# A change to a kernel

A Trainium2 kernel in raw Bass. Each change is traced through the code before it is run; then its result is given, and at the end why.

## The inputs

From the reference program:

~~~python
kernel_name = 'mk_cond_seq_d2_seqx_r4_3ef755'
~~~

The reference program's inputs, by name, type and shape:

~~~text
x: float32 [16, 256, 256]
itok_B_6_14: int32 [16]
itok_B_34_63: int32 [16]
fside_Bx16xSxS_0: float32 [16, 16, 256, 256]
mask_Bx1xSxS_bk0: bool [16, 1, 256, 256]
L0_cond_ln_g: float32 [256]
L0_cond_ln_b: float32 [256]
L0_cond_subj_emb: float32 [32, 64]
L0_cond_hyp_w1: float32 [64, 128]
L0_cond_hyp_b1: float32 [128]
L0_cond_hyp_w2: float32 [128, 128]
L0_cond_hyp_b2: float32 [128]
L0_cond_sty_w1: float32 [128, 64]
L0_cond_sty_b1: float32 [64]
L0_cond_sty_w2: float32 [64, 512]
L0_cond_sty_b2: float32 [512]
L0_cond_router_w: float32 [256, 8]
L0_cond_exp_w1: float32 [8, 256, 1024]
L0_cond_exp_b1: float32 [8, 1024]
L0_cond_exp_w2: float32 [8, 1024, 256]
L0_cond_exp_b2: float32 [8, 256]
L1_cond_W_ada: float32 [256, 512]
L1_cond_b_ada: float32 [512]
L1_cond_Wq: float32 [256, 256]
L1_cond_bq: float32 [256]
L1_cond_Wk: float32 [256, 256]
L1_cond_bk: float32 [256]
L1_cond_Wv: float32 [256, 256]
L1_cond_bv: float32 [256]
L1_cond_Wo: float32 [256, 256]
L1_cond_bo: float32 [256]
L1_cond_W1: float32 [256, 1024]
L1_cond_b1: float32 [1024]
L1_cond_W2: float32 [1024, 256]
L1_cond_b2: float32 [256]
L1_cond_g2: float32 [256]
L1_cond_beta2: float32 [256]
~~~

## The kernel

This version passes the check below. Parts that the changes do not touch are left out, as marked.

~~~python
from contextlib import ExitStack
import numpy as np
import concourse.bass as bass
from concourse import mybir
F32 = mybir.dt.float32
F32R = mybir.dt.float32r
I32 = mybir.dt.int32
U32 = mybir.dt.uint32
U8 = mybir.dt.uint8
ALU = mybir.AluOpType
ACT = mybir.ActivationFunctionType
X = mybir.AxisListType.X
P = 128
B, T, D = 16, 256, 256
J = T // P
C = D // P
# ... lines 17 to 32 left out
    def __init__(self, eng, sem, base=0):
        self.eng, self.sem, self.at = eng, sem, base
# ... lines 35 to 43 left out
def wait_alone(eng, sem, value):
    if isinstance(value, int):
# ... lines 46 to 50 left out
def wait_free(eng, sem, value, alone=False):
    if isinstance(value, int):
        if value > 0:
            eng.wait_ge(sem, value)
    elif alone:
        wait_alone(eng, sem, value)
    else:
        eng.wait_ge(sem, value)
def exists(n):
    return not isinstance(n, int) or 0 <= n < B
# ... lines 61 to 73 left out
def condition_and_route(nc, ctx, io, keep):
    sems = {}
    def sem(name):
        if name not in sems:
            sems[name] = ctx.enter_context(nc.semaphore(name))
        return sems[name]
# ... lines 80 to 220 left out
        for par in range(2):
# ... lines 222 to 360 left out
    def _(pe):
# ... lines 362 to 401 left out
        def turn_in(tile):
            t = tile.t
            pe.wait_ge(sem(f"tile_in{tile.par}"), 16 * (tile.before + 1))
            if isinstance(t, int) and t == 0:
# ... lines 406 to 648 left out
        self.par = offset % 2
        self.before = UNROLL // 2 * round_ + offset // 2
    def ahead(self, n):
        return Tile(self.round, self.offset + n)
def a_tile(t):
    return not isinstance(t, int) or 0 <= t < TILES
# ... lines 655 to 691 left out
        last = pe.matmul(ps_a[:, m * B:(m + 1) * B], w["sty_w2"][:, m * P:(m + 1) * P], w["a3"][:, :], start=True, stop=True)
# ... lines 693 to 737 left out
        last = dve.tensor_scalar(w["angle"][:, i, :], w["q"][:], vec[:, FREQ:FREQ + 1], None, ALU.mult)
    s.then(last)
    for i in range(2):
        last = dve.tensor_scalar(w["turns"][:, i, :], w["angle"][:, i, :], 1.0 / (2 * np.pi), 0.25 * i, ALU.mult, ALU.add)
# ... lines 742 to 746 left out
        last = dve.tensor_scalar(beta[:, c, :], ps_a[:, (C + c) * B:(C + c + 1) * B], vec[:, STY_B2 + C + c:STY_B2 + C + c + 1], None, ALU.add)
# ... lines 748 to 785 left out
def transformer(nc, ctx, io, keep):
    sems = {}
    def sem(name):
        if name not in sems:
            sems[name] = ctx.enter_context(nc.semaphore(name))
        return sems[name]
# ... lines 792 to 802 left out
    wq, wk, wv, wo = [sb(n, [P, C, D]) for n in ("wq", "wk", "wv", "wo")]
# ... lines 804 to 815 left out
    xmT = sb("xmT", [P, C, T])
# ... lines 817 to 844 left out
    ps_out, ps_k, ps_q = [bank(n) for n in ("ps_out", "ps_k", "ps_q")]
    ps_up = [ps_q, ps_k]
    ps_down = [ps_out, ps_q]
# ... lines 848 to 872 left out
    def _(sp):
# ... lines 874 to 884 left out
        def keep_rows(n, par):
            sp.wait_ge(sem("xmT_ready"), C * (n + 1))
            wait_free(sp, sem("wo_done"), n - 1, alone=True)
            sp.dma_start(xmT_kept[par][:], xmT[:]).then_inc(sem("xm_kept"), 16)
# ... lines 889 to 894 left out
                    sp.dma_start(io[name].rearrange("(m p) t -> p m t", p=P), part[name][:].bitcast(F32)).then_inc(sem("split_sent"), 16)
        def bring_stacks(n, par):
            sp.wait_ge(sem("split_sent"), 64 * n)
            if isinstance(n, int) and n < 2:
                sp.wait_ge(sem("q_zeroed1"), 1)
            if at_least(n, 2):
                sp.wait_ge(sem("scores_done"), H * (n - 1))
            for term in range(len(PASS_ROWS)):
                for i in range(2):
                    for which in ("q", "k"):
                        dst, src = stack_rows(which, term, i, par)
                        sp.dma_start(dst, src).then_inc(sem("stack_in"), 16)
        def step(n, par):
            starting = isinstance(n, int) and n < 0
            if exists(n + 2):
                load_x(n + 2)
            if exists(n + 1):
                load_mask(n + 1)
            if exists(n):
                load_bias(n, RING)
                load_bias(n, RING + 1)
            if exists(n - 2):
                sp.wait_ge(sem("result_ready"), n - 1)
                sp.dma_start(out_rows[bass.ds(n - 2, 1)].rearrange("b p j d -> p (b j) d"), result[:]).then_inc(sem("out_sent"), 16)
            if exists(n + 1):
                if starting:
                    load_bias(n + 1, 0)
                keep_rows(n + 1, 1 - par)
                if starting:
                    first_stack(sp, "q")
                    for c in range(1, RING):
                        load_bias(n + 1, c)
                else:
                    send_parts(n + 1)
            if exists(n):
                load_bias(n, RING + 2)
            if exists(n + 1) and not starting:
                bring_stacks(n + 1, 1 - par)
            if exists(n):
                load_bias(n, RING + 3)
            if exists(n + 1) and not starting:
                for c in range(RING):
                    load_bias(n + 1, c)
        entries(sp, step)
        sp.wait_ge(sem("out_sent"), 16 * B)
    @block.gpsimd
    def _(pool):
        pool.memset(minus_half[:], -0.5).then_inc(sem("half_set2"), 1)
        pool.wait_ge(sem("half_set2"), 1)
        def rsqrt(out, var, ready, done, n):
            pool.wait_ge(sem(ready), n + 1)
            pool.tensor_tensor(out[:], var[:, :, 1], minus_half[:], ALU.pow).then_inc(sem(done), 1)
        def gather(n):
            wait_free(pool, sem("src_read"), n)
            wait_free(pool, sem("xmT_ready"), C * n)
            pool.tensor_copy(gate_now[:], gates[:, bass.ds(n, 1), :, :].rearrange("p b k j -> p (b k j)")).then_inc(sem("entry_cols"), 1)
            pool.tensor_copy(mod_now[:, 0, :], scale[:, :, bass.ds(n, 1)].rearrange("p c b -> p (c b)")).then_inc(sem("entry_cols"), 1)
            pool.tensor_copy(mod_now[:, 1, :], shift[:, :, bass.ds(n, 1)].rearrange("p c b -> p (c b)")).then_inc(sem("entry_cols"), 1)
            pool.tensor_copy(row_now[:], out_row[:, bass.ds(n, 1), :].rearrange("p b q -> p (b q)")).then_inc(sem("entry_cols"), 1)
            wait_alone(pool, sem("entry_cols"), 4 * (n + 1))
            for q in range(K * J):
                pool.indirect_dma_start(picked_rows[:, q, :], None, io["expert_out"],
                                        bass.IndirectOffsetOnAxis(ap=row_now[:, q:q + 1], axis=0),
                                        bounds_check=TILES * TOK - 1, oob_is_err=False).then_inc(sem("rows_in"), 16)
        def lower_gelu(n, pair):
            wait_alone(pool, sem("act_upper"), 4 * n + pair + 1)
            at = 2 * pair % 4
            pool.tensor_tensor(act_part["lo"][:, 2 * pair:2 * pair + 2, :], up_f[:, at:at + 2, :],
                               act_part["hi"][:, 2 * pair:2 * pair + 2, :].bitcast(F32), ALU.subtract).then_inc(sem("act_split"), 1)
        def take_mask(n, par):
            wait_alone(pool, sem("mask_in"), 16 * (n + 1))
            if at_least(n, 2):
                wait_alone(pool, sem("scores_done"), H * (n - 1))
            pool.tensor_scalar(mask_f[par][:], mask[:].bitcast(U8), 1.0, None, ALU.mult).then_inc(sem("mask_taken"), 1)
        def prepare_sum(n):
            pool.wait_ge(sem("x3_ready"), n + 1)
            wait_free(pool, sem("out_sent"), 16 * n)
            pool.tensor_tensor(x3b[:], x3[:], spread(b2[:], [P, J, D], 1), ALU.add).then_inc(sem("x3b_ready"), 1)
        def step(n, par):
            if exists(n + 2):
# ... lines 975 to 980 stand in the diff
            if exists(n - 1):
                for pair in range(4):
                    lower_gelu(n - 1, pair)
            if exists(n + 2):
                rsqrt(rstd, mv, "var_ready", "rstd_ready", n + 2)
        entries(pool, step)
    @block.scalar
    def _(act):
        for dst, name in ((wq, "wq"), (wk, "wk"), (wv, "wv")):
            act.dma_start(dst[:], io[name]).then_inc(sem("qkv_in"), 16)
        act.dma_start(bv[:], io["rows"][0].partition_broadcast(P)).then_inc(sem("qkv_in"), 16)
        act.activation(q_stack[1][:].bitcast(F32R), spread(const[:, ONES:ONES + 1], [P, H, T], 1), ACT.Copy, scale=0.0).then_inc(sem("q_zeroed1"), 1)
        def load_layer():
            for c, dst in enumerate(raw):
                act.dma_start(dst, io["ff_w1"][:, c, :]).then_inc(sem("fold_in"), 16)
            for i, dst in enumerate(b1_row):
                act.dma_start(dst, io["ff_b1"][i * 512:(i + 1) * 512].partition_broadcast(P)).then_inc(sem("fold_in"), 16)
            for i, dst in enumerate((bo, b2)):
                act.dma_start(dst[:], io["rows"][1 + i].partition_broadcast(P)).then_inc(sem("layer_in"), 16)
            act.dma_start(wo[:], io["wo"]).then_inc(sem("layer_in"), 16)
        def load_w2():
            act.wait_ge(sem("w1_lower"), C)
            for i, dst in enumerate(raw):
                act.dma_start(dst, io["ff_w2"][:, 4 * i:4 * i + 4, :].rearrange("p f d -> p (f d)")).then_inc(sem("w2_in"), 16)
        def exponentials(n, h, par):
            act.wait_ge(sem("neg_ready"), J * (H * n + h + 1))
            for j in range(J):
                act.activation(head_rows(h, j), head_rows(h, j), ACT.Exp, scale=-1.0,
                               bias=neg_max[par][:, h, j:j + 1], accum_out=total[par][:, h, j:j + 1]).then_inc(sem("p_ready"), 1)
        def take_probT(n, h):
            act.wait_ge(sem("p_turned"), H * n + h + 1)
            wait_free(act, sem("pv_done"), GROUPS * n + h // GROUP - 1)
            act.activation(probT[:, h % (2 * GROUP), :, :], halves(ps_p[h % 2][:, :]), ACT.Copy).then_inc(sem("pT_scalar"), 1)
# ... lines 1014 to 1020 stand in the diff
                               scale=mod_now[:, 0, c:c + 1]).then_inc(sem("xmT_ready"), 1)
        def upper(n, which, bank, shift_by):
            act.wait_ge(sem(f"{which}_done"), n + 1)
            if isinstance(n, int) and n == 1:
                act.wait_ge(sem(f"{which}_sent"), 32)
            elif at_least(n, 2):
                act.wait_ge(sem("split_sent"), 64 * (n - 1))
            for m in range(C):
                act.activation(part[f"{which}_hi"][:, m, :], bank[:, m * T:(m + 1) * T], ACT.Identity,
                               bias=shift_by[:, m:m + 1]).then_inc(sem(f"{which}_split"), 1)
        def take_ctx(n, g):
            act.wait_ge(sem("pv_done"), GROUPS * n + (g + 1) * (GROUPS // 2))
            wait_free(act, sem("wo_done"), n)
            act.activation(ctxT[:, g, :], ps_ctx[:, g * T:(g + 1) * T], ACT.Copy).then_inc(sem("ctx_taken"), 1)
        def take_hT(n):
            act.wait_ge(sem("h_turned"), n + 1)
            wait_free(act, sem("ff1_done"), 4 * n)
            act.activation(hT_part["hi"][:], halves(ps_k[:, :]), ACT.Identity, bias=1.0).then_inc(sem("hT_upper"), 1)
        def tanh(n, pair):
            act.wait_ge(sem("ff1_done"), 4 * n + pair + 1)
            wait_free(act, sem("gelu_ready"), 4 * n + pair - 1)
            at = 2 * pair % 4
            act.activation(tanh_f[:, at:at + 2, :], halves(ps_up[pair % 2][:, :]), ACT.Tanh, scale=0.851).then_inc(sem("tanh2_ready"), 1)
        def upper_gelu(n, pair):
            act.wait_ge(sem("gelu_ready"), 4 * n + pair + 1)
            wait_free(act, sem("ff2_done"), n)
            at = 2 * pair % 4
            act.activation(act_part["hi"][:, 2 * pair:2 * pair + 2, :], up_f[:, at:at + 2, :], ACT.Copy).then_inc(sem("act_upper"), 1)
        def step(n, par):
            starting = isinstance(n, int) and n == -1
            for h in range(H):
                ahead, head = neighbour(n, h, 1)
                if exists(n - 1) and 8 <= h < 12:
                    tanh(n - 1, h - 8)
                if h == 2 and exists(n - 1):
                    take_ctx(n - 1, 1)
                if h == 3 and exists(n + 1):
                    upper(n + 1, "k", ps_k, vec[:, K_B:K_B + C])
                if h == 6 and exists(n - 1):
                    take_hT(n - 1)
                if exists(ahead):
                    exponentials(ahead, head, par if head else 1 - par)
                if h == 1 and exists(n + 1):
                    if starting:
                        act.wait_ge(sem("setup_done"), 1)
                    upper(n + 1, "q", ps_q, q_b)
                if exists(n) and by_scalar(h):
                    take_probT(n, h)
                if isinstance(n, int) and n == 0 and h == 14:
                    load_w2()
                if isinstance(n, int) and n == 1 and h == 8:
                    act.wait_ge(sem("w2_lower"), 2)
                if h == 10 and exists(n):
                    take_ctx(n, 0)
                if exists(n + 2) and h == (7 if starting else 15):
                    modulate(n + 2)
                if starting and h == 6:
                    first_stack(act, "k")
                    load_layer()
                if exists(n - 1) and 8 <= h < 12:
                    upper_gelu(n - 1, h - 8)
        entries(act, step)
    @block.tensor
    def _(pe):
        def scores(n, h, par):
            if h == 0:
                pe.wait_ge(sem("mask_taken"), n + 1)
                wait_alone(pe, sem("stack_in"), 256 * (n + 1))
            wait_free(pe, sem("neg_ready"), J * (H * n + h - 1), alone=True)
            for j in range(J):
                pe.matmul(ps_s[h % 2][:, j * T:(j + 1) * T], minus_ident[:], mask_f[par][:, j, :],
                          start=True, stop=False)
                last = pe.matmul(ps_s[h % 2][:, j * T:(j + 1) * T], q_stack[par][:, h, j * P:(j + 1) * P].bitcast(F32R),
                                 k_stack[par][:, h // 2, :].bitcast(F32R), start=False, stop=True)
            last.then_inc(sem("scores_done"), 1)
        def turn_probs(n, h):
            pe.wait_ge(sem("p_ready"), J * (H * n + h + 1))
            before, head = neighbour(n, h, -2)
            if exists(before):
                wait_probT(pe, before, head)
            for kt in range(J):
                for j in range(J):
                    last = pe.transpose(ps_p[h % 2][:, kt * T + j * P:kt * T + (j + 1) * P], head_rows(h, j)[:, kt * P:(kt + 1) * P], ident)
            last.then_inc(sem("p_turned"), 1)
        def weigh(n, m, par):
            end = GROUP * m + GROUP - 1
            pe.wait_ge(sem("pT_scalar"), (H - len(BY_VECTOR)) * n + taken_by(end, True))
            pe.wait_ge(sem("pT_vector"), len(BY_VECTOR) * n + taken_by(end, False))
            g, side = m // 2, m % 2
            if m == 0:
                pe.wait_ge(sem("v_ready"), J * (n + 1))
            if side == 0:
                wait_free(pe, sem("ctx_taken"), C * n + g)
            for kt in range(J):
                for i in range(GROUP):
                    at = m * V_STEP + i * 32 - side * HD
                    last = pe.matmul(ps_ctx[i * 32:(i + 1) * 32, g * T:(g + 1) * T], v_pad[par][:, kt, at:at + 32],
                                     probT[:, side * GROUP + i, kt, :],
                                     start=(side == 0 and kt == 0), stop=(side == 1 and kt == J - 1))
            last.then_inc(sem("pv_done"), 1)
        def wait_probT(eng, n, h):
            if by_scalar(h):
                eng.wait_ge(sem("pT_scalar"), (H - len(BY_VECTOR)) * n + taken(h))
            else:
                eng.wait_ge(sem("pT_vector"), len(BY_VECTOR) * n + taken(h))
        def turn_inv(n):
            pe.wait_ge(sem("inv_ready"), n + 1)
            wait_free(pe, sem("result_ready"), n)
            for j in range(J):
                last = pe.transpose(ps_out[0:H, j * P:(j + 1) * P], inv[:, j, :], ident)
            last.then_inc(sem("inv_turned"), 1)
        def spread_inv(n):
            wait_alone(pe, sem("invT_ready"), n + 1)
            for m in range(C):
                last = pe.matmul(ps_out[:, m * T:(m + 1) * T], const[0:H, SPREAD + m * P:SPREAD + (m + 1) * P], invT[:, :],
                                 start=True, stop=True)
            last.then_inc(sem("inv_spread"), 1)
        def turn_x(n):
            pe.wait_ge(sem("xn2_ready"), J * (n + 1))
            wait_free(pe, sem("gelu_ready"), 4 * (n - 2))
            for c in range(C):
                for j in range(J):
                    last = pe.transpose(ps_k[:, c * T + j * P:c * T + (j + 1) * P], xn[:, j, c * P:(c + 1) * P], ident)
            last.then_inc(sem("xnT2_done"), 1)
        def output(n, par):
            pe.wait_ge(sem("ctxT_ready"), n + 1)
            pe.wait_ge(sem("xm_kept"), 16 * (n + 1))
            for j in range(J):
                for m in range(C):
                    sums = ps_out[:, j * D + m * P:j * D + (m + 1) * P]
                    for c in range(C):
                        pe.matmul(sums, ctxT[:, c, j * P:(j + 1) * P], wo[:, c, m * P:(m + 1) * P], start=(c == 0), stop=False)
                    last = pe.matmul(sums, xmT_kept[par][:, m, j * P:(j + 1) * P], ident, start=False, stop=True)
            last.then_inc(sem("wo_done"), 1)
        def query_or_key(n, which, w, bank):
            if which == "q":
                pe.wait_ge(sem("xmT_ready"), C * (n + 1))
                wait_free(pe, sem("result_ready"), n - 2)
            for m in range(C):
                for c in range(C):
# ... lines 1161 to 1172 stand in the diff
            if exists(n + 2):
                pe.wait_ge(sem("k_split"), 2 * C * (n + 3))
            for c in range(C):
                for j in range(J):
                    last = pe.transpose(ps_k[:, c * T + j * P:c * T + (j + 1) * P], h_rows[:, j, c * P:(c + 1) * P], ident)
            last.then_inc(sem("h_turned"), 1)
        def feed_up(n, pair):
            if pair == 0:
                pe.wait_ge(sem("hT_upper"), n + 1)
                if exists(n + 2):
                    pe.wait_ge(sem("v_ready"), J * (n + 3))
            elif pair >= 2:
                pe.wait_ge(sem("gelu_ready"), 4 * n + pair - 1)
            for i in range(2):
                f = 2 * pair + i
                sums = ps_up[pair % 2][:, i * T:(i + 1) * T]
                for c in range(C):
                    for a in ("hi", "lo"):
                        pe.matmul(sums, w1[a][:, c, f * P:(f + 1) * P], hT_part["hi"][:, c, :], start=(c == 0 and a == "hi"), stop=False)
                if f == 0:
                    pe.wait_ge(sem("hT_split"), n + 1)
                for c in range(C):
                    last = pe.matmul(sums, w1["hi"][:, c, f * P:(f + 1) * P], hT_part["lo"][:, c, :], start=False, stop=(c == C - 1))
            last.then_inc(sem("ff1_done"), 1)
        def feed_down(n, quarter):
            half, j = quarter // 2, quarter % 2
            pe.wait_ge(sem("act_split"), 4 * n + (4 if half else 2))
            if quarter == 1:
                pe.wait_ge(sem("gelu_ready"), 4 * n + 3)
            for f in range(4 * half, 4 * half + 4):
                for k, (a, b) in enumerate(PASSES):
                    last = pe.matmul(ps_down[j][:, 0:D], act_part[a][:, f, j * P:(j + 1) * P], w2[b][:, f, :],
                                     start=(f == 0 and k == 0), stop=(f == F - 1 and k == 2))
            if quarter == 3:
                last.then_inc(sem("ff2_done"), 1)
        def fold_norm():
            pe.wait_ge(sem("less_gain_ready"), 1)
            pe.wait_ge(sem("k_split"), 2 * C * 2)
            for i in range(2):
                for c in range(C):
                    last = pe.matmul(ps_fold[i][:, :], less_gain[:, c, :], raw[c][:, i * 512:(i + 1) * 512],
                                     start=(c == 0), stop=(c == C - 1))
            last.then_inc(sem("norm_folded"), 1)
        def step(n, par):
            for h in range(H):
                ahead, head = neighbour(n, h, 2)
                if exists(ahead):
                    scores(ahead, head, par if head >= 2 else 1 - par)
                if exists(n):
                    turn_probs(n, h)
                if isinstance(n, int) and n == 0 and h == 8:
                    fold_norm()
                if isinstance(n, int) and n == 0 and h == 15:
                    pe.wait_ge(sem("fold_taken"), 1)
                if isinstance(n, int) and n == 1 and h == 3:
                    pe.wait_ge(sem("layer_in"), 16 * 3)
                if isinstance(n, int) and n == 1 and h == 7:
                    pe.wait_ge(sem("w1_lower"), C)
                if isinstance(n, int) and n == 1 and h == 11:
                    pe.wait_ge(sem("w2_lower"), 2)
                if exists(n - 1):
                    if h == 0:
                        turn_inv(n - 1)
                    if h == 1:
                        spread_inv(n - 1)
                    if h == 3:
                        output(n - 1, 1 - par)
                if exists(n + 1):
                    if isinstance(n, int) and n == -1 and h == 0:
                        pe.wait_ge(sem("setup_done"), 1)
                    if h == 0:
# ... lines 1244 to 1251 stand in the diff
                    if 7 <= h < 11:
                        feed_up(n - 1, h - 7)
                    if 11 <= h < 15:
                        feed_down(n - 1, h - 11)
                if exists(n + 2) and h == (7 if isinstance(n, int) and n == -1 else 15):
                    turn_x(n + 2)
                if h % GROUP == 1:
                    before, head = neighbour(n, h, -GROUP - 1)
                    if exists(before):
                        weigh(before, head // GROUP, par if head < H - GROUP else 1 - par)
        entries(pe, step)
    @block.vector
    def _(dve):
        def chain(name, count, n):
            return Steps(dve, sem(name), count * n)
        def combine_first(n):
            wait_free(dve, sem("xn2_ready"), J * n)
            dve.wait_ge(sem("x2_in"), 16 * (n + 1))
            dve.wait_ge(sem("rows_in"), 16 * K * J * (n + 1))
            dve.wait_ge(sem("entry_cols"), 4 * (n + 1))
            for j in range(J):
                last = dve.scalar_tensor_tensor(src[:, j, :], picked_rows[:, j, :], gate_now[:, j:j + 1], x[:, j, :], ALU.mult, ALU.add)
            last.then_inc(sem("src_started"), 1)
        def combine_second(n):
            dve.wait_ge(sem("src_started"), n + 1)
            for j in range(J):
                last = dve.scalar_tensor_tensor(src[:, j, :], picked_rows[:, J + j, :], gate_now[:, J + j:J + j + 1], src[:, j, :],
                                                ALU.mult, ALU.add)
            last.then_inc(sem("src_read"), 1)
        def input_moments(n):
            s = chain("src_step", 2, n)
            wait_alone(dve, sem("src_read"), n + 1)
            for j in range(J):
                last = dve.bn_stats(stats[:, j, :], src[:, j, :])
            s.then_alone(last)
            for j in range(J):
                last = dve.bn_aggr(mv[:, j, :], stats[:, j, :])
            s.then(last)
            dve.tensor_scalar(mv[:, :, 1], mv[:, :, 1], 1e-5, None, ALU.add).then_inc(sem("var_ready"), 1)
        def normalise(n):
            dve.wait_ge(sem("rstd_ready"), n + 1)
            for j in range(J):
                dve.tensor_scalar(xn[:, j, :], src[:, j, :], mv[:, j, 0:1], rstd[:, j:j + 1],
                                  ALU.subtract, ALU.mult).then_inc(sem("xn2_ready"), 1)
        def minimum(n, h, par):
            wait_alone(dve, sem("scores_done"), H * n + h + 1)
            if h % CHUNK == 0:
                c = h // CHUNK
                wait_alone(dve, sem(f"bias_in{c % RING}"), 16 * (2 * n + c // RING + 1))
            for j in range(J):
                dve.tensor_tensor_reduce(head_rows(h, j), ps_s[h % 2][:, j * T:(j + 1) * T], head_rows(h, j), -1.0, LARGEST,
                                         ALU.add, ALU.min, neg_max[par][:, h, j:j + 1]).then_inc(sem("neg_ready"), 1)
        def take_probT(n, h):
            dve.wait_ge(sem("p_turned"), H * n + h + 1)
            wait_free(dve, sem("pv_done"), GROUPS * n + h // GROUP - 1)
            dve.tensor_copy(probT[:, h % (2 * GROUP), :, :], halves(ps_p[h % 2][:, :])).then_inc(sem("pT_vector"), 1)
        def inverse(n, par):
            s = chain("inv_step", 2, n)
            dve.wait_ge(sem("p_ready"), J * H * (n + 1))
            wait_free(dve, sem("inv_turned"), n)
            s.did(dve.tensor_scalar(undefined[:], neg_max[par][:], 1e10, 0.0, ALU.mult, ALU.mult))
            s.then(dve.reciprocal(inv[:].rearrange("p j h -> p h j"), total[par][:]))
            dve.tensor_tensor(inv[:], inv[:], undefined[:].rearrange("p h j -> p j h"), ALU.add).then_inc(sem("inv_ready"), 1)
        def take_inv(n):
            dve.wait_ge(sem("inv_turned"), n + 1)
            wait_free(dve, sem("inv_spread"), n)
            dve.tensor_copy(invT[:], ps_out[0:H, 0:T]).then_inc(sem("invT_ready"), 1)
        def scale_ctx(n):
            dve.wait_ge(sem("inv_spread"), n + 1)
            dve.wait_ge(sem("ctx_taken"), C * (n + 1))
            dve.tensor_tensor(ctxT[:], ctxT[:], halves(ps_out[:, :]), ALU.mult).then_inc(sem("ctxT_ready"), 1)
        def lower(n, which, bank, shift_by):
            dve.wait_ge(sem(f"{which}_split"), C * (2 * n + 1))
            for m in range(C):
# ... lines 1326 to 1332 stand in the diff
                dve.tensor_tensor(v_pad[par][:, kt, :].rearrange("p (m w) -> p m w", m=GROUPS)[:, :, 0:GROUP * 32]
                                  .rearrange("p m (i w) -> p m i w", i=GROUP)[:, :, :, 0:HD],
                                  ps_q[:, kt * D:(kt + 1) * D].rearrange("p (m i w) -> p m i w", m=GROUPS, w=HD),
                                  bv[:].rearrange("p (m i w) -> p m i w", m=GROUPS, w=HD), ALU.add).then_inc(sem("v_ready"), 1)
        def residual(n):
            dve.wait_ge(sem("wo_done"), n + 1)
            wait_free(dve, sem("h_rows_ready"), J * n)
            wait_free(dve, sem("x3b_ready"), n)
            dve.tensor_tensor(x3[:], halves(ps_out[:, :]), spread(bo[:], [P, J, D], 1), ALU.add).then_inc(sem("x3_ready"), 1)
        def moments(n):
            s = chain("ln2_step", 2, n)
            wait_alone(dve, sem("x3_ready"), n + 1)
            for j in range(J):
                last = dve.bn_stats(stats2[:, j, :], x3[:, j, :])
            s.then_alone(last)
            wait_free(dve, sem("rstd2_ready"), n, alone=True)
            for j in range(J):
                last = dve.bn_aggr(mv2[:, j, :], stats2[:, j, :])
            s.then(last)
            dve.tensor_scalar(mv2[:, :, 1], mv2[:, :, 1], 1e-5, None, ALU.add).then_inc(sem("var2_ready"), 1)
        def normalise2(n):
            dve.wait_ge(sem("rstd2_ready"), n + 1)
            wait_free(dve, sem("h_turned"), n)
            for j in range(J):
                dve.tensor_scalar(h_rows[:, j, :], x3[:, j, :], mv2[:, j, 0:1], rstd2[:, j:j + 1],
                                  ALU.subtract, ALU.mult).then_inc(sem("h_rows_ready"), 1)
        def split_hT(n):
            dve.wait_ge(sem("hT_upper"), n + 1)
            dve.scalar_tensor_tensor(hT_part["lo"][:], halves(ps_k[:, :]), 1.0, hT_part["hi"][:].bitcast(F32),
                                     ALU.add, ALU.subtract).then_inc(sem("hT_split"), 1)
        def gelu(n, pair):
            dve.wait_ge(sem("tanh2_ready"), 4 * n + pair + 1)
            wait_free(dve, sem("act_split"), 4 * n + pair - 1)
            at = 2 * pair % 4
            dve.scalar_tensor_tensor(up_f[:, at:at + 2, :], tanh_f[:, at:at + 2, :], 1.0, halves(ps_up[pair % 2][:, :]),
                                     ALU.add, ALU.mult).then_inc(sem("gelu_ready"), 1)
        def finish(n):
            dve.wait_ge(sem("ff2_done"), n + 1)
            dve.wait_ge(sem("x3b_ready"), n + 1)
            for j in range(J):
                last = dve.tensor_tensor(result[:, j, :], ps_down[j][:, 0:D], x3b[:, j, :], ALU.add)
            last.then_inc(sem("result_ready"), 1)
        def prepare_attention():
            dve.wait_ge(sem("qkv_in"), 16 * 4)
            dve.tensor_scalar(wq[:], wq[:], 1.0 / 4, None, ALU.mult)
            dve.tensor_scalar(minus_ident[:], ident, MASKED, None, ALU.mult)
            dve.tensor_scalar(q_b[:], vec[:, Q_B:Q_B + C], 1.0 / 4, None, ALU.mult).then_inc(sem("setup_done"), 1)
        def prepare_fold():
            dve.wait_ge(sem("fold_in"), 16 * 4)
            for c in range(C):
                last = dve.tensor_scalar(less_gain[:, c, :], const[:, ONES:ONES + P], vec[:, LN2_B + c:LN2_B + c + 1],
                                         vec[:, LN2_G + c:LN2_G + c + 1], ALU.mult, ALU.subtract)
            last.then_inc(sem("less_gain_ready"), 1)
        def fold():
            s = Steps(dve, sem("rest_step"))
            dve.wait_ge(sem("norm_folded"), 1)
            for i, bank in enumerate(ps_fold):
                last = dve.tensor_tensor(b1_row[i], bank[:, :], b1_row[i], ALU.add)
            last.then_inc(sem("fold_taken"), 1)
            dve.wait_ge(sem("fold_taken"), 1)
            for i in range(2):
                last = dve.tensor_scalar(b1_row[i], b1_row[i], 1.0 / D, None, ALU.mult)
            s.then(last)
        def fold_w1(c):
            for i in range(2):
                cols = raw[c][:, i * 512:(i + 1) * 512]
                dve.scalar_tensor_tensor(cols, cols, vec[:, LN2_G + c:LN2_G + c + 1], b1_row[i], ALU.mult, ALU.add
                                         ).then_inc(sem("w1_folded"), 1)
        def split_w1(c):
            dve.wait_ge(sem("w1_folded"), 2 * (c + 1))
            dve.tensor_copy(w1["hi"][:, c, :], raw[c]).then_inc(sem("w1_rounded"), 1)
            dve.wait_ge(sem("w1_rounded"), c + 1)
            dve.tensor_tensor(w1["lo"][:, c, :], raw[c], w1["hi"][:, c, :].bitcast(F32), ALU.subtract).then_inc(sem("w1_lower"), 1)
        def w2_rows(piece, i):
            return w2[piece][:, 4 * i:4 * i + 4, :].rearrange("p f d -> p (f d)")
        def split_w2(i):
            dve.wait_ge(sem("w2_in"), 16 * 2)
            dve.tensor_scalar(w2_rows("hi", i), raw[i], 0.5, None, ALU.mult).then_inc(sem("w2_rounded"), 1)
            dve.wait_ge(sem("w2_rounded"), i + 1)
            dve.scalar_tensor_tensor(w2_rows("lo", i), raw[i], 0.5, w2_rows("hi", i).bitcast(F32), ALU.mult, ALU.subtract
                                     ).then_inc(sem("w2_lower"), 1)
        def split_weights(n, h):
            if n == 0:
                if h == 6:
                    prepare_fold()
                if h == 9:
                    fold()
                if 10 <= h < 12:
                    fold_w1(h - 10)
                if 12 <= h < 14:
                    split_w1(h - 12)
            elif n == 1:
                if 2 <= h < 4:
                    split_w2(h - 2)
        def step(n, par):
            if isinstance(n, int) and n == -1:
                prepare_attention()
            for h in range(H):
                ahead, head = neighbour(n, h, 1)
                if exists(ahead):
                    minimum(ahead, head, par if head else 1 - par)
                if exists(n) and not by_scalar(h):
                    take_probT(n, h)
                if isinstance(n, int):
                    split_weights(n, h)
                if exists(n - 1):
                    if h == 0:
                        take_inv(n - 1)
                    if h == 2:
                        scale_ctx(n - 1)
                    if h == 4:
                        residual(n - 1)
# ... lines 1445 to 1451 stand in the diff
                if exists(n + 1):
                    if h == 1:
# ... lines 1454 to 1463 stand in the diff
                    input_moments(n + 2)
                    normalise(n + 2)
                elif exists(n + 2) and not (isinstance(n, int) and n == -1):
                    if h == 11:
                        combine_first(n + 2)
                    if h == 12:
                        combine_second(n + 2)
                    if h == 13:
                        input_moments(n + 2)
                    if h == 14:
                        normalise(n + 2)
                if h == H - 1:
                    if exists(n):
                        inverse(n, par)
                    if exists(n - 1):
                        finish(n - 1)
        dve.memset(q_stack[0][:], 0.0).then_inc(sem("q_zeroed0"), 1)
        for i in range(2):
            dve.memset(v_pad[i][:], 0.0).then_inc(sem("v_zeroed"), 1)
        entries(dve, step)
def at_least(n, least):
    return not isinstance(n, int) or n >= least
def layers(nc, io):
    with ExitStack() as ctx:
        keep = {
            "const": ctx.enter_context(nc.sbuf_tensor("const", [P, CONSTS], F32)),
            "vec": ctx.enter_context(nc.sbuf_tensor("vec", [P, VECS], F32)),
            "gates": ctx.enter_context(nc.sbuf_tensor("gates", [P, B, K, J], F32)),
            "out_row": ctx.enter_context(nc.sbuf_tensor("out_row", [P, B, K * J], U32)),
            "scale": ctx.enter_context(nc.sbuf_tensor("scale", [P, C, B], F32)),
            "shift": ctx.enter_context(nc.sbuf_tensor("shift", [P, C, B], F32)),
            "xn": ctx.enter_context(nc.sbuf_tensor("xn", [P, J, D], F32)),
            "consts_in": ctx.enter_context(nc.semaphore("consts_in")),
        }
        io["dispatch"] = nc.dram_tensor("dispatch", (E * REGION, D), F32, kind="Internal").ap()
        io["expert_out"] = nc.dram_tensor("expert_out", (TILES * TOK, D), F32, kind="Internal").ap()
        for name in ("q_hi", "q_lo", "k_hi", "k_lo"):
            io[name] = nc.dram_tensor(name + "_rows", (D, T), F32, kind="Internal").ap()
        with ExitStack() as first:
            condition_and_route(nc, first, io, keep)
        with ExitStack() as second:
            transformer(nc, second, io, keep)
def kernel(**inputs):
    import concourse.bacc as bacc
    from concourse.bass_utils import run_bass_kernel_spmd
    given = {k: np.asarray(v) for k, v in inputs.items()}
    def first(name):
        return given["L0_cond_" + name]
    def second(name):
        return given["L1_cond_" + name]
    def columns(v):
        return np.pad(v, (0, -len(v) % P)).reshape(-1, P).T
    def chunks(w):
        return np.ascontiguousarray(w.reshape(-1, P, w.shape[-1]).transpose(1, 0, 2))
    ctx_rows = np.arange(D).reshape(C, 2, GROUP, HD).transpose(0, 2, 1, 3).reshape(D)
    freq = np.exp(np.arange(D // 2, dtype=np.float32) * np.float32(-np.log(10000.0) / (D // 2 - 1))).astype(np.float32)
    const = np.zeros((P, CONSTS), np.float32)
    const[:, IDENT:IDENT + P] = np.eye(P)
    const[:, BELOW:BELOW + P] = np.triu(np.ones((P, P)), 1)
    const[:, ONES:ONES + P] = 1
    const[:, SLOT:SLOT + E] = np.arange(E)
    const[:, TILE_NO:TILE_NO + TILES] = np.arange(TILES)
    const[:, REGION_ROW:REGION_ROW + E] = np.arange(E) * REGION
    const[0:H, SPREAD:SPREAD + D] = np.kron(np.eye(H), np.ones((1, HD)))[:, ctx_rows]
    vec = np.concatenate([columns(first(n)) for n in ("ln_g", "ln_b", "hyp_b1", "hyp_b2", "sty_b1", "sty_b2")]
                         + [columns(second(n)) for n in ("b_ada", "bq", "bk", "b1", "g2", "beta2")]
                         + [columns(freq)], axis=1).astype(np.float32)
    arrays = {
        "x": given["x"].reshape(B * T, D),
        "subject": given["itok_B_6_14"].reshape(B, 1).view(np.uint32),
        "timestep": given["itok_B_34_63"],
        "bias": given["fside_Bx16xSxS_0"],
        "mask": given["mask_Bx1xSxS_bk0"].reshape(B, T, T).view(np.uint32),
        "vec": vec, "const": const,
        "subj_emb": first("subj_emb"), "hyp_w1": first("hyp_w1"), "hyp_w2": first("hyp_w2"),
        "sty_w1": first("sty_w1"), "sty_w2": first("sty_w2"),
        "ada_w": chunks(second("W_ada")), "router": chunks(first("router_w")),
        "w1": first("exp_w1").reshape(E, C, P, FF).transpose(2, 0, 1, 3).reshape(P, E, C * FF),
        "w2": first("exp_w2").reshape(E, F, P, D).transpose(2, 0, 1, 3).reshape(P, E, F * D),
        "b1": first("exp_b1").reshape(E, F, P).transpose(2, 0, 1), "b2": first("exp_b2"),
        "wq": chunks(second("Wq")), "wk": chunks(second("Wk")), "wv": chunks(second("Wv")), "wo": chunks(second("Wo")[ctx_rows]),
# ... lines 1545 to 1555 left out
~~~

## The check

Each version is built for the chip and then run in the instruction-level simulator with its race detector on. The run must end, and the outputs must be finite and agree with the reference within bounds. A version can fail by a data race, a semaphore race, a deadlock, NaN or inf, wrong values, a read of memory that it has not written, or a refusal by the build. The simulator fills memory that was never written with NaN and refuses most reads of bytes that still belong to an earlier tile.

## Change 1, to the kernel above

~~~diff
--- before.py
+++ after.py
@@ -975,6 +975,7 @@
                 gather(n + 2)
             if exists(n - 1):
                 rsqrt(rstd2, mv2, "var2_ready", "rstd2_ready", n - 1)
+                pool.wait_ge(sem("h_rows_ready"), J * n)
                 prepare_sum(n - 1)
             if exists(n + 1):
                 take_mask(n + 1, 1 - par)
@@ -1014,7 +1015,7 @@
         def modulate(n):
             act.wait_ge(sem("xnT2_done"), n + 1)
             act.wait_ge(sem("entry_cols"), 4 * (n + 1))
-            wait_free(act, sem("v_done"), n)
+            wait_free(act, sem("v_done"), J * n)
             wait_free(act, sem("xm_kept"), 16 * n)
             for c in range(C):
                 act.activation(xmT[:, c, :], ps_k[:, c * T:(c + 1) * T], ACT.Identity, bias=mod_now[:, 1, c:c + 1],
@@ -1161,12 +1162,12 @@
                     last = pe.matmul(bank[:, m * T:(m + 1) * T], w[:, c, m * P:(m + 1) * P], xmT[:, c, :],
                                      start=(c == 0), stop=(c == C - 1))
             last.then_inc(sem(f"{which}_done"), 1)
-        def values(n):
-            pe.wait_ge(sem("q_split"), 2 * C * (n + 1))
-            for kt in range(J):
-                for c in range(C):
-                    last = pe.matmul(ps_q[:, kt * D:(kt + 1) * D], xmT[:, c, kt * P:(kt + 1) * P], wv[:, c, :],
-                                     start=(c == 0), stop=(c == C - 1))
+        def values(n, kt):
+            if kt == 0:
+                pe.wait_ge(sem("q_split"), 2 * C * (n + 1))
+            for c in range(C):
+                last = pe.matmul(ps_q[:, kt * D:(kt + 1) * D], xmT[:, c, kt * P:(kt + 1) * P], wv[:, c, :],
+                                 start=(c == 0), stop=(c == C - 1))
             last.then_inc(sem("v_done"), 1)
         def turn_h(n):
             pe.wait_ge(sem("h_rows_ready"), J * (n + 1))
@@ -1244,8 +1245,8 @@
                         query_or_key(n + 1, "q", wq, ps_q)
                     if h == 2:
                         query_or_key(n + 1, "k", wk, ps_k)
-                    if h == 4:
-                        values(n + 1)
+                    if 4 <= h < 6:
+                        values(n + 1, h - 4)
                 if exists(n - 1):
                     if h == 6:
                         turn_h(n - 1)
@@ -1326,7 +1327,7 @@
                 dve.scalar_tensor_tensor(part[f"{which}_lo"][:, m, :], bank[:, m * T:(m + 1) * T], shift_by[:, m:m + 1],
                                          part[f"{which}_hi"][:, m, :].bitcast(F32), ALU.add, ALU.subtract).then_inc(sem(f"{which}_split"), 1)
         def take_values(n, par):
-            dve.wait_ge(sem("v_done"), n + 1)
+            dve.wait_ge(sem("v_done"), J * (n + 1))
             if at_least(n, 2):
                 dve.wait_ge(sem("pv_done"), GROUPS * (n - 1))
             for kt in range(J):
@@ -1445,7 +1446,7 @@
                         moments(n - 1)
                     if h == 5:
                         normalise2(n - 1)
-                    if h == 6:
+                    if h == 6 and not exists(n + 1):
                         split_hT(n - 1)
                     if 8 <= h < 12:
                         gelu(n - 1, h - 8)
@@ -1454,10 +1455,12 @@
                         lower(n + 1, "q", ps_q, q_b)
                     if h == 3:
                         lower(n + 1, "k", ps_k, vec[:, K_B:K_B + C])
-                    if h == 5:
-                        if isinstance(n, int) and n == -1:
-                            dve.wait_ge(sem("v_zeroed"), 2)
-                        take_values(n + 1, 1 - par)
+                if exists(n + 1) and h == 6:
+                    if isinstance(n, int) and n == -1:
+                        dve.wait_ge(sem("v_zeroed"), 2)
+                    take_values(n + 1, 1 - par)
+                    if exists(n - 1):
+                        split_hT(n - 1)
                 if isinstance(n, int) and n == -1 and h == 6:
                     combine_first(n + 2)
                     combine_second(n + 2)
~~~

### Trace

1. The hunks in order.
 - Pool `step`: adds `pool.wait_ge(sem("h_rows_ready"), J * n)` between `rsqrt(rstd2...)` and `prepare_sum(n - 1)`.
 - Scalar `modulate`: the threshold on `v_done` goes from `n` to `J * n`; it guards `xmT`.
 - Tensor `values`: now takes `kt`, has one increment of `v_done` per `kt`, and waits on `q_split` only at `kt == 0`; bank `ps_q`.
 - Tensor `step`: `values(n + 1, h - 4)` at h = 4 and 5.
 - Vector `take_values`: the threshold on `v_done` goes from `n + 1` to `J * (n + 1)`.
 - Vector `step`: `take_values` moves from h = 5 to h = 6. `split_hT(n - 1)` follows it, or stays alone where entry n + 1 does not exist.

2. Count of `v_done`, with J = 256 // 128 = 2. Step -1 runs `values(0, 0)` and `values(0, 1)`, giving 2. Step 0 gives 4, step 7 gives 18, and step 14 (entry 15) gives 32. `take_values(0)` waits for 2, `take_values(1)` for 4, `take_values(8)` for 18 and `take_values(15)` for 32. Each equals the count after both halves. Only the tensor queue increments it, and matmuls complete in program order by the Trainium skill's TensorE page, so no other increment can meet the wait. The printed waits on `v_done` are both updated.

3. Does `xmT` stay safe? `modulate(n)` overwrites it for entry n and waits for `v_done` >= 2n, the second half of `values(n - 1)`. For n = 1 that is 2, for n = 8 it is 16. `modulate(0)` skips it through `wait_free` with 0. The q and k matmuls precede the values on the same queue. The kept copy is covered by `wait_free(act, sem("xm_kept"), 16 * n)`. Closed.

4. Does splitting the values across h = 4 and h = 5 disturb `ps_q`? Half 0 writes columns 0..255 and half 1 columns 256..511 of one 2 KiB bank. The `start` of half 1 clears the written-bits of the bank, but half 0 has ended its accumulation, and clearing touches bits, not data. Between the halves the tensor queue runs `weigh` if its h matches (h = 5 comes after the values), then `scores` on `ps_s` and `turn_probs` on `ps_p`. None of them names `ps_q`. No reader collides: `upper` and `lower` of q ended before `q_split` reached `2 * C * (n + 1)`, waited for at `kt == 0`, and `take_values` waits for both halves before reading half 0.

5. Who writes `ps_q` after the later `take_values`? `feed_up(n - 1, 0)` at h = 7 uses `ps_up[0] = ps_q` and waits for `v_ready` >= `J * (n + 2)` when entry n + 1 exists, which is exactly the count after `take_values(n + 1)`. In step 5: entry 6, value 14, and 7 entries times 2 is 14. Closed by that wait.

6. Early steps have no `feed_up`. In step 0 `query_or_key(1, "q")` writes `ps_q` after `take_values(0)`. It waits for `xmT_ready` >= 4, from `modulate(1)`, which waits for `xnT2_done`, from `turn_x(1)`, which waits for `xn2_ready` >= 4, from `normalise(1)`. In step -1 at h = 6 the new block stands above `combine_first(n + 2)`, so `take_values(0)` still precedes `normalise(1)` on the vector queue, strict FIFO by the skill. In step 1, `query_or_key(2, "q")` depends the same way on `normalise(2)` at h = 14 of step 0, after `take_values(1)` at h = 6. Closed.

7. Step 0 has one reordering: `split_weights(0, 6)` calls `prepare_fold()` before the new `take_values(1)`, where formerly it came after. `fold_norm()` at h = 8 writes `ps_fold` after waiting for `less_gain_ready` and `k_split` >= `2 * C * 2`, with no wait on `v_ready`. Could `ps_fold` contain `ps_q`? Its definition is left out. The explicit wait names the release of `ps_k` by entry 1. That wait would be as implicit as one on `take_values` if the author had leaned on vector order, so the printed evidence points to `ps_k` and a bank idle in step 0, such as `ps_out` (no `turn_inv` before step 1). No fault is shown; a small residue remains.

8. `v_pad` write: `take_values(n + 1)` waits for `pv_done` >= `GROUPS * n` from n + 1 = 2 on. The last `weigh` of entry n - 1 is issued at an h of step n with `h % GROUP == 1` whose neighbour lies in the previous entry, before its current-entry ones. With 32-partition pieces over 128 partitions GROUP is 4, so that is h = 1. A write at h = 6 only comes later than before. Zeroing is still awaited in step -1 by `v_zeroed` >= 2. The reader, `weigh` with m = 0, waits for `v_ready` >= `J * (n + 1)`.

9. Is `split_hT` run exactly once for each entry? Step 0: `exists(-1)` is false, so none. Steps 1 to 14, or a register n where `exists` gives True: the first branch is off and the nested call runs. Step 15: `exists(16)` is false, so the first branch runs. Step 16, if traced: likewise for entry 15. It reads `ps_k`; the next writer is `feed_up` pair 1 at h = 8, after pair 0 waited for `hT_split` at f = 0. Closed.

10. Deadlock around h = 6 in a middle step. Vector: `minimum` head 7, a possible `take_probT(6)`, `take_values`, `split_hT`. The wait on `v_done` needs tensor h = 5: `scores` head 7 needs `neg_ready` of head 5, `turn_probs(5)` needs exponentials of head 5 and `probT` of head 3, all from vector work at h <= 5. `split_hT` needs `hT_upper`, from scalar `take_hT` at h = 6, which needs `turn_h` at tensor h = 6. That one needs `scores` head 8 (`neg_ready` head 6, vector h = 5), `turn_probs(6)` (exponentials head 6, scalar h = 5), `h_rows_ready` from `normalise2` at vector h = 5, and `k_split` from h = 3. Nothing needs vector work after `take_values`. `feed_up` at h = 7 needs `v_ready` and `hT_split`, and neither vector call waits for tensor h = 7. No cycle.

11. Starting step: scalar `modulate(1)` at h = 7 needs `v_done` 2 from tensor h = 4 and 5, and `turn_x(1)` at tensor h = 7, which needs vector h = 6. `take_values(0)` there needs only those values and `v_zeroed`. `values(0, 0)` needs `q_split` from h = 1. No cycle.

12. Pool's new wait: in step n, `J * n` is the count after `normalise2(n - 1)`: 2 in step 1, 16 in step 8. `normalise2(n - 1)` needs `rstd2_ready` >= n, which pool issues just before the wait, and `h_turned` of the previous entry. `residual(n - 1)` needs `x3b_ready` >= n - 1, from the previous `prepare_sum`. `take_mask(n + 1)` is delayed past vector h = 5, but its user `scores(n + 1, 0)` comes at tensor h = 14. `lower_gelu` needs `act_upper` from h = 8 onwards and comes after it on pool already. No cycle, and a wait with a register value in this plain form already stands in `rsqrt`.

13. After the pool wait, does `x3` survive? `residual(n)` waits for `x3b_ready` >= n before overwriting `x3`, so `prepare_sum(n - 1)` reads it intact. `finish(n - 1)` waits for `x3b_ready` >= n at h = 15. Closed.

14. Weighing: counts, bank reuse, buffer reuse and queue cycles all close on printed lines. The riskiest new access is the later read of `ps_q` by `take_values` at h = 6 against `feed_up` pair 0, closed by `pe.wait_ge(sem("v_ready"), J * (n + 3))`; the unseen `ps_fold` is the remaining doubt. The forecast is a pass.

Verdict before the run: it passes the check (chance of passing: 87 in 100).

### Result

The version passed the check.

## Why change 1 passed

A near version failed with a data race:

~~~text
PsumBankConflict: PSUM bank conflict (core 0): DVE READ(ps_q) and the earlier PE WRITE(ps_q) both use PSUM bank 7, partitions 0-31, and nothing orders them: the earlier instruction is PE instruction #4188 and engine DVE is only synchronized with PE instructions through #4186.
Prior Instruction I-9585 :  PE Matmult out=[dt.float32@ps_q_set+256:[[512, 128], [1, 256]]] in=[dt.float32@wv_set+256:[[512, 128], [1, 256]], dt.float32@xmT_set+384:[[512, 128], [1, 128]]] start_tensor_calc=False stop_tensor_calc=True tile_size=(128, 128) tile_position=(0, 0)  update:S[v_done]++1
[cut]
~~~

From that version to this one:

~~~diff
--- before.py
+++ after.py
@@ -1328,8 +1328,8 @@
                                          part[f"{which}_hi"][:, m, :].bitcast(F32), ALU.add, ALU.subtract).then_inc(sem(f"{which}_split"), 1)
         def take_values(n, par):
+            dve.wait_ge(sem("v_done"), J * (n + 1))
             if at_least(n, 2):
                 dve.wait_ge(sem("pv_done"), GROUPS * (n - 1))
             for kt in range(J):
-                dve.wait_ge(sem("v_done"), J * n + kt + 1)
                 dve.tensor_tensor(v_pad[par][:, kt, :].rearrange("p (m w) -> p m w", m=GROUPS)[:, :, 0:GROUP * 32]
                                   .rearrange("p m (i w) -> p m i w", i=GROUP)[:, :, :, 0:HD],
@@ -1447,5 +1447,5 @@
                     if h == 5:
                         normalise2(n - 1)
-                    if h == 6:
+                    if h == 6 and not exists(n + 1):
                         split_hT(n - 1)
                     if 8 <= h < 12:
@@ -1456,8 +1456,10 @@
                     if h == 3:
                         lower(n + 1, "k", ps_k, vec[:, K_B:K_B + C])
-                    if h == 5:
-                        if isinstance(n, int) and n == -1:
-                            dve.wait_ge(sem("v_zeroed"), 2)
-                        take_values(n + 1, 1 - par)
+                if exists(n + 1) and h == 6:
+                    if isinstance(n, int) and n == -1:
+                        dve.wait_ge(sem("v_zeroed"), 2)
+                    take_values(n + 1, 1 - par)
+                    if exists(n - 1):
+                        split_hT(n - 1)
                 if isinstance(n, int) and n == -1 and h == 6:
                     combine_first(n + 2)
~~~

The easiest place to break is PSUM bank `ps_q`. `values` now fills it in two calls, h = 4 for `kt` 0 and h = 5 for `kt` 1, and both halves lie in one bank. `take_values` keeps them apart with `dve.wait_ge(sem("v_done"), J * (n + 1))` ahead of its `kt` loop, so VectorE reads half 0 only after TensorE has finished half 1.

The near version waited inside the loop for `J * n + kt + 1`. That covers the bytes of half 0 but lets the read overlap the writes of half 1. Its message shows this: the prior matmul writes `ps_q_set+256` from `xmT_set+384`, which is `kt` 1, `c` 1. It is PE instruction #4188, and DVE is synchronised only through #4186. Each half has C = 2 matmuls, so #4186 is the PE instruction just before half 1. In step -1 that is the end of half 0. Nothing orders DVE after the matmuls of half 1.

The deciding rule is in the message and in the Trainium skill's PSUM page: accesses by two engines to one bank and quadrant must be ordered, even at disjoint columns. The move to h = 6 does not supply this order. In steps 1 to 14 the next writer, `feed_up` pair 0, is held by its wait on `v_ready`.

On a chip. No chip run of this version is shown, and a pass in the simulator leaves that open.

The trace in hindsight. The forecast was right. Step 4 decided it: "`take_values` waits for both halves before reading half 0", with both halves placed in one 2 KiB bank; step 2 supplies the counts (2, 4, 18, 32, recounted). Step 7 rested on left-out lines: the banks of `ps_fold` are not printed, and "such as `ps_out`" was a guess. The pass shows that the simulator found no conflict there, without saying which banks they are. Step 8 derived GROUP = 4 by inference; the reshape `(C, 2, GROUP, HD)` of 256 rows agrees with it when HD is 16.

To carry over. When a matmul result is produced in pieces inside one PSUM bank, check that the other engine's first read waits for the last piece written to that bank and quadrant, not merely for the piece it reads, unless the tensor queue waits for that read before it writes the next piece.
